# Attention stage: weight-transpose tile shape and the Vector engine's synchronisation around layer-norm statistics and top-k removal

A Trainium2 kernel in raw Bass, reviewed for correctness before it was run.

## The reference

~~~python
import numpy as np
import jax
import jax.numpy as jnp
def _softmax(x, axis=-1):
    return jax.nn.softmax(x, axis=axis)
def _gelu(x):
    return jax.nn.gelu(x, approximate=True)
def _silu(x):
    return jax.nn.silu(x)
def _sigmoid(x):
    return jax.nn.sigmoid(x)
def _layernorm(x, axis=-1, eps=1e-05):
    m = jnp.mean(x, axis=axis, keepdims=True)
    v = jnp.var(x, axis=axis, keepdims=True)
    return (x - m) / jnp.sqrt(v + eps)
def _scatter_add(tgt, idx, src, axis=0):
    return tgt.at[idx].add(src)
def _segment_sum(src, seg, n):
    return jax.ops.segment_sum(src, seg, n)
kernel_name = 'mk_vit_tower_cls_d1_tok_img512_r4_ab0b83'
def setup_inputs(seed: int=0):
    np.random.seed(seed)
    _w = jnp.asarray
    def _rec_inputs():
        import jax
        import jax.numpy as jnp
        _rk = jax.random.key(seed)
        x = 7.57192e-06 + 1.00007 * jax.random.normal(jax.random.fold_in(_rk, 1), (64, 3, 224, 224), jnp.float32)
        cls_tok = 0.02 * jax.random.normal(jax.random.fold_in(_rk, 5), (1, 1, 128), jnp.float32)
        return (x, cls_tok)
    x, cls_tok = _rec_inputs()
    def _L0_tok_setup():
        import jax, jax.numpy as jnp
        import numpy as np
        DEPTH = 4
        HEADS = 8
        DIM = 128
        HID = 256
        P = 16
        IMG = 224
        GRID = IMG // P
        NPATCH = GRID * GRID
        NTOK = NPATCH + 1
        BATCH = 64
        EPS = 1e-05
        def layernorm(x, w, b):
            mu = jnp.mean(x, axis=-1, keepdims=True)
            var = jnp.mean(jnp.square(x - mu), axis=-1, keepdims=True)
            return (x - mu) * jax.lax.rsqrt(var + EPS) * w + b
        key = jax.random.key(seed)
        ks = jax.random.split(key, 12)
        s = 0.02
        inp = {'x': jax.random.normal(ks[0], (BATCH, 3, IMG, IMG), jnp.float32), 'conv_w': jax.random.normal(ks[1], (3 * P * P, DIM), jnp.float32) * s, 'conv_b': jnp.zeros((DIM,), jnp.float32), 'cls_token': jax.random.normal(ks[2], (1, 1, DIM), jnp.float32) * s, 'pos_embed': jax.random.normal(ks[3], (1, NTOK, DIM), jnp.float32) * s, 'ln1_w': jnp.ones((DEPTH, DIM), jnp.float32), 'ln1_b': jnp.zeros((DEPTH, DIM), jnp.float32), 'qkv_w': jax.random.normal(ks[4], (DEPTH, DIM, 3 * DIM), jnp.float32) * s, 'qkv_b': jnp.zeros((DEPTH, 3 * DIM), jnp.float32), 'proj_w': jax.random.normal(ks[5], (DEPTH, DIM, DIM), jnp.float32) * s, 'proj_b': jnp.zeros((DEPTH, DIM), jnp.float32), 'ln2_w': jnp.ones((DEPTH, DIM), jnp.float32), 'ln2_b': jnp.zeros((DEPTH, DIM), jnp.float32), 'fc1_w': jax.random.normal(ks[6], (DEPTH, DIM, HID), jnp.float32) * s, 'fc1_b': jnp.zeros((DEPTH, HID), jnp.float32), 'fc2_w': jax.random.normal(ks[7], (DEPTH, HID, DIM), jnp.float32) * s, 'fc2_b': jnp.zeros((DEPTH, DIM), jnp.float32), 'norm_w': jnp.ones((DIM,), jnp.float32), 'norm_b': jnp.zeros((DIM,), jnp.float32)}
        return inp
    _L0_tok_all = _L0_tok_setup()
    _L0_tok_in = {k: v for k, v in _L0_tok_all.items() if k in ('conv_w', 'conv_b', 'cls_token', 'pos_embed', 'ln1_w', 'ln1_b', 'qkv_w', 'qkv_b', 'proj_w', 'proj_b', 'ln2_w', 'ln2_b', 'fc1_w', 'fc1_b', 'fc2_w', 'fc2_b', 'norm_w', 'norm_b')}
    del _L0_tok_all
    def _L0_attn_setup():
        import jax, jax.numpy as jnp
        import numpy as np
        NUM_HEADS = 8
        TOPK_RATIO = 0.1
        key = jax.random.key(seed)
        ks = jax.random.split(key, 8)
        B, N, D = (1, 128, 128)
        f = lambda k, s, sc=1.0: jax.random.normal(k, s, dtype=jnp.float32) * sc
        return {'x': f(ks[0], (B, N, D)), 'Wq': f(ks[1], (D, D), 0.02), 'Wk': f(ks[2], (D, D), 0.02), 'Wv': f(ks[3], (D, D), 0.02), 'Wo': f(ks[4], (D, D), 0.02), 'pW1': f(ks[5], (64, 1), 0.5), 'pb1': jnp.zeros((64,), jnp.float32), 'pW2': f(ks[6], (1, 64), 0.5), 'pb2': jnp.zeros((1,), jnp.float32)}
    _L0_attn_all = _L0_attn_setup()
    _L0_attn_in = {k: v for k, v in _L0_attn_all.items() if k in ('Wq', 'Wk', 'Wv', 'Wo', 'pW1', 'pb1', 'pW2', 'pb2')}
    del _L0_attn_all
    def _L0_ffn_setup():
        import jax, jax.numpy as jnp
        import numpy as np
        from jax import lax
        N_HEADS = 8
        D_KEYS = 128
        HALF = D_KEYS // 2
        N_KEYS = 64
        TOP_K = 8
        D_MODEL = 128
        def _forward(queries, Wq, bq, keys, w_down, w_up):
            N, T, D = queries.shape
            x = queries.reshape(-1, D)
            q = (x @ Wq + bq).reshape(-1, N_HEADS, D_KEYS)
            q1, q2 = (q[..., :HALF], q[..., HALF:])
            s1 = jnp.einsum('bhc,hnc->bhn', q1, keys[:, 0])
            s2 = jnp.einsum('bhc,hnc->bhn', q2, keys[:, 1])
            s1t, i1 = lax.top_k(s1, TOP_K)
            s2t, i2 = lax.top_k(s2, TOP_K)
            all_scores = (s1t[..., :, None] + s2t[..., None, :]).reshape(-1, N_HEADS, TOP_K * TOP_K)
            all_idx = (i1[..., :, None] * N_KEYS + i2[..., None, :]).reshape(-1, N_HEADS, TOP_K * TOP_K)
            scores, best = lax.top_k(all_scores, TOP_K)
            indices = jnp.take_along_axis(all_idx, best, axis=-1)
            w_d = w_down[indices]
            w_u = w_up[indices]
            inner = jnp.einsum('bd,bhkd->bhk', x, w_d)
            vals = jax.nn.relu(inner) * jax.nn.softmax(scores, axis=-1)
            out = jnp.einsum('bhk,bhkd->bd', vals, w_u)
            return out.reshape(N, T, D)
        key = jax.random.key(seed)
        ks = jax.random.split(key, 6)
        N, T = (2, 256)
        queries = jax.random.normal(ks[0], (N, T, D_MODEL), dtype=jnp.float32)
        Wq = jax.random.normal(ks[1], (D_MODEL, N_HEADS * D_KEYS), dtype=jnp.float32) / np.sqrt(D_MODEL)
        bq = jnp.zeros((N_HEADS * D_KEYS,), dtype=jnp.float32)
        bound = 1.0 / np.sqrt(HALF)
        keys = jax.random.uniform(ks[2], (N_HEADS, 2, N_KEYS, HALF), dtype=jnp.float32, minval=-bound, maxval=bound)
        w_down = jax.random.normal(ks[3], (N_KEYS * N_KEYS, D_MODEL), dtype=jnp.float32) * 0.02
        w_up = jax.random.normal(ks[4], (N_KEYS * N_KEYS, D_MODEL), dtype=jnp.float32) * 0.02
        return {'queries': queries, 'Wq': Wq, 'bq': bq, 'keys': keys, 'w_down': w_down, 'w_up': w_up}
    _L0_ffn_all = _L0_ffn_setup()
    _L0_ffn_in = {k: v for k, v in _L0_ffn_all.items() if k in ('Wq', 'bq', 'keys', 'w_down', 'w_up')}
    del _L0_ffn_all
    return {'x': x, 'cls_tok': cls_tok, 'L0_tok_conv_w': _L0_tok_in['conv_w'], 'L0_tok_conv_b': _L0_tok_in['conv_b'], 'L0_tok_cls_token': _L0_tok_in['cls_token'], 'L0_tok_pos_embed': _L0_tok_in['pos_embed'], 'L0_tok_ln1_w': _L0_tok_in['ln1_w'], 'L0_tok_ln1_b': _L0_tok_in['ln1_b'], 'L0_tok_qkv_w': _L0_tok_in['qkv_w'], 'L0_tok_qkv_b': _L0_tok_in['qkv_b'], 'L0_tok_proj_w': _L0_tok_in['proj_w'], 'L0_tok_proj_b': _L0_tok_in['proj_b'], 'L0_tok_ln2_w': _L0_tok_in['ln2_w'], 'L0_tok_ln2_b': _L0_tok_in['ln2_b'], 'L0_tok_fc1_w': _L0_tok_in['fc1_w'], 'L0_tok_fc1_b': _L0_tok_in['fc1_b'], 'L0_tok_fc2_w': _L0_tok_in['fc2_w'], 'L0_tok_fc2_b': _L0_tok_in['fc2_b'], 'L0_tok_norm_w': _L0_tok_in['norm_w'], 'L0_tok_norm_b': _L0_tok_in['norm_b'], 'L0_attn_Wq': _L0_attn_in['Wq'], 'L0_attn_Wk': _L0_attn_in['Wk'], 'L0_attn_Wv': _L0_attn_in['Wv'], 'L0_attn_Wo': _L0_attn_in['Wo'], 'L0_attn_pW1': _L0_attn_in['pW1'], 'L0_attn_pb1': _L0_attn_in['pb1'], 'L0_attn_pW2': _L0_attn_in['pW2'], 'L0_attn_pb2': _L0_attn_in['pb2'], 'L0_ffn_Wq': _L0_ffn_in['Wq'], 'L0_ffn_bq': _L0_ffn_in['bq'], 'L0_ffn_keys': _L0_ffn_in['keys'], 'L0_ffn_w_down': _L0_ffn_in['w_down'], 'L0_ffn_w_up': _L0_ffn_in['w_up']}
def reference(x, cls_tok, L0_tok_conv_w, L0_tok_conv_b, L0_tok_cls_token, L0_tok_pos_embed, L0_tok_ln1_w, L0_tok_ln1_b, L0_tok_qkv_w, L0_tok_qkv_b, L0_tok_proj_w, L0_tok_proj_b, L0_tok_ln2_w, L0_tok_ln2_b, L0_tok_fc1_w, L0_tok_fc1_b, L0_tok_fc2_w, L0_tok_fc2_b, L0_tok_norm_w, L0_tok_norm_b, L0_attn_Wq, L0_attn_Wk, L0_attn_Wv, L0_attn_Wo, L0_attn_pW1, L0_attn_pb1, L0_attn_pW2, L0_attn_pb2, L0_ffn_Wq, L0_ffn_bq, L0_ffn_keys, L0_ffn_w_down, L0_ffn_w_up):
    import jax
    import jax.numpy as jnp
    def _L0_tok_ref(x, conv_w, conv_b, cls_token, pos_embed, ln1_w, ln1_b, qkv_w, qkv_b, proj_w, proj_b, ln2_w, ln2_b, fc1_w, fc1_b, fc2_w, fc2_b, norm_w, norm_b):
        import jax, jax.numpy as jnp
        import numpy as np
        DEPTH = 4
        HEADS = 8
        DIM = 128
        HID = 256
        P = 16
        IMG = 224
        GRID = IMG // P
        NPATCH = GRID * GRID
        NTOK = NPATCH + 1
        BATCH = 64
        EPS = 1e-05
        def layernorm(x, w, b):
            mu = jnp.mean(x, axis=-1, keepdims=True)
            var = jnp.mean(jnp.square(x - mu), axis=-1, keepdims=True)
            return (x - mu) * jax.lax.rsqrt(var + EPS) * w + b
        B = x.shape[0]
        hd = DIM // HEADS
        scale = hd ** (-0.5)
        patches = x.reshape(B, 3, GRID, P, GRID, P)
        patches = patches.transpose(0, 2, 4, 1, 3, 5).reshape(B, NPATCH, 3 * P * P)
        tok = patches @ conv_w + conv_b
        cls = jnp.broadcast_to(cls_token, (B, 1, DIM))
        h = jnp.concatenate([cls, tok], axis=1) + pos_embed
        for i in range(DEPTH):
            y = layernorm(h, ln1_w[i], ln1_b[i])
            qkv = (y @ qkv_w[i] + qkv_b[i]).reshape(B, NTOK, 3, HEADS, hd)
            qkv = qkv.transpose(2, 0, 3, 1, 4)
            q, k, v = (qkv[0], qkv[1], qkv[2])
            attn = jax.nn.softmax(jnp.einsum('bhnd,bhmd->bhnm', q, k) * scale, axis=-1)
            o = jnp.einsum('bhnm,bhmd->bhnd', attn, v)
            o = o.transpose(0, 2, 1, 3).reshape(B, NTOK, DIM)
            h = h + (o @ proj_w[i] + proj_b[i])
            y = layernorm(h, ln2_w[i], ln2_b[i])
            y = jax.nn.gelu(y @ fc1_w[i] + fc1_b[i], approximate=False)
            h = h + (y @ fc2_w[i] + fc2_b[i])
        return layernorm(h, norm_w, norm_b)
    def _L0_attn_ref(x, Wq, Wk, Wv, Wo, pW1, pb1, pW2, pb2):
        import jax, jax.numpy as jnp
        import numpy as np
        NUM_HEADS = 8
        TOPK_RATIO = 0.1
        B, N, D = x.shape
        H = NUM_HEADS
        dh = D // H
        def heads(y):
            return y.reshape(B, N, H, dh).transpose(0, 2, 1, 3)
        Q = heads(x @ Wq.T)
        K = heads(x @ Wk.T)
        V = heads(x @ Wv.T)
        alpha = jnp.einsum('bhnd,bhsd->bhns', Q, K) * dh ** 0.25
        mag = jnp.abs(alpha)
        hid = jax.nn.silu(jax.lax.stop_gradient(mag)[..., None] * pW1[:, 0] + pb1)
        phase = hid @ pW2[0] + pb2[0]
        re = alpha * jnp.cos(phase)
        im = alpha * jnp.sin(phase)
        babs = jnp.sqrt(re * re + im * im)
        probs = babs / (babs.sum(-1, keepdims=True) + 1e-08)
        k = max(1, int(TOPK_RATIO * N))
        tp, ti = jax.lax.top_k(probs, k)
        tp = tp / (tp.sum(-1, keepdims=True) + 1e-08)
        Vg = jax.vmap(jax.vmap(lambda v, i: v[i]))(V, ti)
        out = jnp.einsum('bhnk,bhnkd->bhnd', tp, Vg)
        out = out.transpose(0, 2, 1, 3).reshape(B, N, D)
        return out @ Wo.T
    def _L0_ffn_ref(queries, Wq, bq, keys, w_down, w_up):
        import jax, jax.numpy as jnp
        import numpy as np
        from jax import lax
        N_HEADS = 8
        D_KEYS = 128
        HALF = D_KEYS // 2
        N_KEYS = 64
        TOP_K = 8
        D_MODEL = 128
        def _forward(queries, Wq, bq, keys, w_down, w_up):
            N, T, D = queries.shape
            x = queries.reshape(-1, D)
            q = (x @ Wq + bq).reshape(-1, N_HEADS, D_KEYS)
            q1, q2 = (q[..., :HALF], q[..., HALF:])
            s1 = jnp.einsum('bhc,hnc->bhn', q1, keys[:, 0])
            s2 = jnp.einsum('bhc,hnc->bhn', q2, keys[:, 1])
            s1t, i1 = lax.top_k(s1, TOP_K)
            s2t, i2 = lax.top_k(s2, TOP_K)
            all_scores = (s1t[..., :, None] + s2t[..., None, :]).reshape(-1, N_HEADS, TOP_K * TOP_K)
            all_idx = (i1[..., :, None] * N_KEYS + i2[..., None, :]).reshape(-1, N_HEADS, TOP_K * TOP_K)
            scores, best = lax.top_k(all_scores, TOP_K)
            indices = jnp.take_along_axis(all_idx, best, axis=-1)
            w_d = w_down[indices]
            w_u = w_up[indices]
            inner = jnp.einsum('bd,bhkd->bhk', x, w_d)
            vals = jax.nn.relu(inner) * jax.nn.softmax(scores, axis=-1)
            out = jnp.einsum('bhk,bhkd->bd', vals, w_u)
            return out.reshape(N, T, D)
        return _forward(queries, Wq, bq, keys, w_down, w_up)
    h = _L0_tok_ref(x, L0_tok_conv_w, L0_tok_conv_b, L0_tok_cls_token, L0_tok_pos_embed, L0_tok_ln1_w, L0_tok_ln1_b, L0_tok_qkv_w, L0_tok_qkv_b, L0_tok_proj_w, L0_tok_proj_b, L0_tok_ln2_w, L0_tok_ln2_b, L0_tok_fc1_w, L0_tok_fc1_b, L0_tok_fc2_w, L0_tok_fc2_b, L0_tok_norm_w, L0_tok_norm_b)
    h = jnp.concatenate([jnp.broadcast_to(cls_tok, (h.shape[0], 1, h.shape[2])), h], axis=1)
    h = h + _L0_attn_ref(_layernorm(h, axis=-1), L0_attn_Wq, L0_attn_Wk, L0_attn_Wv, L0_attn_Wo, L0_attn_pW1, L0_attn_pb1, L0_attn_pW2, L0_attn_pb2)
    h = h + _L0_ffn_ref(_layernorm(h, axis=-1), L0_ffn_Wq, L0_ffn_bq, L0_ffn_keys, L0_ffn_w_down, L0_ffn_w_up)
    return h
_drawn_inputs = setup_inputs
def setup_inputs(seed=0):
    import zlib
    import numpy as np
    out = dict(_drawn_inputs(seed))
    spreads = {'L0_tok_conv_b': (0.0, 0.1),
     'L0_tok_ln1_w': (1.0, 0.6),
     'L0_tok_ln1_b': (0.0, 0.489),
     'L0_tok_qkv_b': (0.0, 0.1),
     'L0_tok_proj_b': (0.0, 0.1),
     'L0_tok_ln2_w': (1.0, 0.6),
     'L0_tok_ln2_b': (0.0, 0.667),
     'L0_tok_fc1_b': (0.0, 0.1),
     'L0_tok_fc2_b': (0.0, 0.1),
     'L0_tok_norm_w': (1.0, 0.2),
     'L0_tok_norm_b': (0.0, 0.1),
     'L0_attn_pb1': (0.0, 0.8),
     'L0_ffn_bq': (0.0, 0.8)}
    factors = {'cls_tok': 8.0,
     'L0_tok_cls_token': 8.0,
     'L0_attn_Wq': 5.531,
     'L0_attn_Wk': 5.282,
     'L0_attn_pW1': 8.0,
     'L0_attn_pW2': 8.0,
     'L0_ffn_Wq': 8.0,
     'L0_ffn_keys': 8.0,
     'L0_ffn_w_down': 8.0,
     'L0_ffn_w_up': 8.0}
    for name, (base, spread) in spreads.items():
        noise = np.random.default_rng([zlib.crc32(name.encode()), seed]).standard_normal(out[name].shape)
        drawn = base * np.exp(spread * noise) if base else spread * noise
        out[name] = jnp.asarray(drawn.astype(out[name].dtype))
    for name, factor in factors.items():
        out[name] = (out[name] * factor).astype(out[name].dtype)
    return out
~~~

## The kernel before

This version passed the check below.

Parts that the change does not touch are left out, as marked.

~~~python
from contextlib import ExitStack
import concourse.bass as bass
from concourse import mybir
ALU = mybir.AluOpType
ACT = mybir.ActivationFunctionType
AX = mybir.AxisListType
F32 = mybir.dt.float32
DIM = 128
HEADS = 8
HD = DIM // HEADS
HID = 256
PATCHES = 196
TOK = PATCHES + 1
C = 99
W = 2 * C
KC = 3 * 16 * 16 // 128
G = 4
EPS = 1e-5
PARTS = 3
QPARTS, KPARTS = (0, 0, 0, 1, 1, 2), (0, 1, 2, 0, 1, 0)
STACK = len(QPARTS) * HD
QW, KW, VW, PW, F1W, F2W = 0, 128, 256, 384, 640, 896
VB, PB, F2B = 1152, 1280, 1408
LN1W, LN1B, LN2W, LN2B, QB, KB, F1B = 1536, 1537, 1538, 1539, 1540, 1541, 1542
NW = 1544
# ... lines 26 to 39 left out
def build_tower(nc, ctx, B, DEPTH, x_in, base_in, convw_in, layer_in, h, ident):
    NG = B // G
    sb = lambda name, shape: ctx.enter_context(nc.sbuf_tensor(name, shape, F32))
    sem = lambda name: ctx.enter_context(nc.semaphore(name))
    XB = 3
    with ExitStack() as c2:
        xbuf = c2.enter_context(nc.sbuf_tensor("xbuf", [128, XB, KC, W], F32))
        convw = c2.enter_context(nc.sbuf_tensor("convw", [128, KC, DIM], F32))
        base = c2.enter_context(nc.sbuf_tensor("base", [C, 2, 2, DIM], F32))
        emb = [c2.enter_context(nc.psum_tensor(f"emb{i}", [C, 2, DIM], F32)) for i in range(2)]
# ... lines 50 to 84 left out
    NPAIR = 2
    with ExitStack() as c2:
        sb = lambda name, shape, dt=F32: c2.enter_context(nc.sbuf_tensor(name, shape, dt))
# ... lines 88 to 110 left out
        PAIR = [c2.enter_context(nc.psum_tensor(f"PAIR{i}", [C, 2, 512], F32)) for i in range(NPAIR)]
        FR = [c2.enter_context(nc.psum_tensor(f"FR{i}", [128, 512], F32)) for i in range(2)]
        WK = [c2.enter_context(nc.psum_tensor(f"WK{i}", [128, 512], F32)) for i in range(2)]
        EARLY = 2
        FRONT_AT = {(2, 2): 0, (3, 0): 1, (3, 3): 2}
# ... lines 116 to 141 left out
        SEAT = {"S": 0, "ST": 1}
# ... lines 143 to 155 left out
        stats_done = [Count(sem(f"stats_done{n}"), 2 * G) for n in range(2)]
        mv_done = [Count(sem(f"mv_done{n}"), 1) for n in range(2)]
        veps_done = [Count(sem(f"veps_done{n}"), 1) for n in range(2)]
        rstd_done = [Count(sem(f"rstd_done{n}"), 1) for n in range(2)]
# ... lines 160 to 264 left out
        def _(pe):
            pe.wait_ge(filled, 6)
            def turn_norm(ps, it, n, a, done):
                for j in (2 * a, 2 * a + 1):
                    upto(pe, z_done[n], it, j + 1)
                    for c in range(2):
                        mm = nc.tensor.transpose(ps[:, (j % 2) * W + c * C:(j % 2) * W + c * C + C], z[:, n, j, c, :], ident[0:C, 0:C])
                mm.then_inc(done, 1)
            def rows(ps, a, src, col, done):
                for j in (2 * a, 2 * a + 1):
                    for c in range(2):
# ... lines 276 to 279 left out
            def front(f, piece):
# ... lines 281 to 286 left out
                for name, col in (("q", QW), ("k", KW)):
                    nc.tensor.matmul(ffree(pe, f, name, a)[:, 0:2 * W], wts[:, col:col + 128], yT[:, 0, 2 * a:2 * a + 2, :],
                                     start=True, stop=True).then_inc(is_fready(name, a), 1)
                rows(ffree(pe, f, "v", a), a, yT[:, 0], VW, is_fready("v", a))
            def scores(f, par, j, p):
                if p == 0 and j % 2 == 0:
# ... lines 293 to 299 left out
            def scores_transposed(it, f, par, j, p):
# ... lines 301 to 303 left out
                for hh in range(2):
                    for kc in range(2):
                        mm = nc.tensor.matmul(ps[:, hh, kc * W:kc * W + W], ks[:, par, 2 * p + hh, j, kc * C:kc * C + C],
                                              qs[:, par, 2 * p + hh, j, :], start=True, stop=True)
                mm.then_inc(pair_ready[SEAT["ST"]].sem, 1)
            def attend(it, f, par, j, half):
# ... lines 310 to 314 left out
                seat_taken(pe, it, "ST", j, 2 * half + 1)
                for kc in range(2):
                    keys = C if kc == 0 else TOK - C
                    for g in range(4):
                        hd = 4 * half + g
                        mm = nc.tensor.matmul(ps[32 * g:32 * g + 32, half * W:half * W + W], vaug[0:keys, par, j, kc, hd, :],
                                              probs[0:keys, hd // 2, hd % 2, kc, :], start=(kc == 0), stop=(kc == 1),
                                              skip_group_check=True)
                mm.then_inc(av_half.sem if half == 0 else is_ready("av", j, 0), 1)
            def turn(it, j):
                ps = free(pe, it, "turn", j)
                taken(pe, it, "av", j, 0)
                for qc in range(2):
                    for half in range(2):
                        n = 2 * qc + half
                        mm = nc.tensor.transpose(ps[0:C, n * 128:n * 128 + 128], oraw[:, j % 2, half, qc * C:qc * C + C], ident[:])
                mm.then_inc(is_ready("turn", j), 1)
            def turn_max(f, j):
# ... lines 333 to 347 left out
            for it, f, img, next_img, par in steps(pe, layer_front, lambda f, par: maxima(f, par, range(EARLY, G))):
                for step in plan:
# ... lines 350 to 366 left out
                    elif what == "oT":
                        ps = free(pe, it, "oT", a)
                        for j in (2 * a, 2 * a + 1):
                            taken(pe, it, "turn", j)
                            for c in range(2):
                                mm = nc.tensor.transpose(ps[:, (j % 2) * W + c * C:(j % 2) * W + c * C + C], o[:, j, c, :], ident[0:C, 0:C])
                        mm.then_inc(is_ready("oT", a), 1)
                    elif what == "proj":
                        taken(pe, it, "oT", a)
                        rows(free(pe, it, "proj", a), a, oT, PW, is_ready("proj", a))
                    elif what == "ln2":
                        turn_norm(free(pe, it, "ln2", a), it, 1, a, is_ready("ln2", a))
# ... lines 379 to 397 left out
        def _(act):
            A = nc.scalar
# ... lines 400 to 462 left out
        def _(dve):
            V = nc.vector
            V.memset(ks[STACK:STACK + PARTS], 1.0).then_inc(filled, 1)
            V.memset(vaug[:, :, :, :, :, 0:HD + 1], 1.0).then_inc(filled, 1)
            V.memset(vaug[:, :, :, :, :, HD + 1:32], 0.0).then_inc(filled, 1)
            V.tensor_copy(identb[:], ident[:]).then_inc(filled, 1)
            def statistics(it, img, n):
                for j in range(G):
# ... lines 471 to 474 left out
                for j in range(G):
                    for c in range(2):
                        agg = V.bn_aggr(mv[:, n, j, c, :], stats[:, n, j, c, :])
                agg.then_inc(mv_done[n].sem, 1)
            def normalise(it, img, n):
                upto(dve, rstd_done[n], it, 1)
# ... lines 481 to 563 left out
        def _(pool):
            P = nc.gpsimd
# ... lines 566 to 568 left out
            def deviations(it, n):
                upto(pool, mv_done[n], it, 1)
                pool.sem_inc(spare, 1)
                P.tensor_scalar(rstd[:, n], mv[:, n, :, :, 1], EPS, None, ALU.add).then_inc(veps_done[n].sem, 1)
# ... lines 573 to 608 left out
def build_norm(nc, B, normw_in, cls_in, h):
    with ExitStack() as ctx:
        sb = lambda name, shape: ctx.enter_context(nc.sbuf_tensor(name, shape, F32))
        sem = lambda name: ctx.enter_context(nc.semaphore(name))
# ... lines 613 to 619 left out
        stats_done = Count(sem("n_stats_done"), 2 * G)
        mv_done = Count(sem("n_mv_done"), 1)
        veps_done = Count(sem("n_veps_done"), 1)
        rstd_done = Count(sem("n_rstd_done"), 1)
# ... lines 624 to 635 left out
        def _(dve):
            def statistics(it, img):
# ... lines 638 to 642 left out
                for j in range(G):
                    for c in range(2):
                        agg = nc.vector.bn_aggr(mv[:, j, c, :], stats[:, j, c, :])
                agg.then_inc(mv_done.sem, 1)
            dve.wait_ge(loaded, 16)
            statistics(0, 0)
# ... lines 649 to 666 left out
        def _(pool):
            nc.gpsimd.memset(neghalf[:], -0.5).then_inc(filled, 1)
            pool.wait_ge(filled, 1)
            with pool.Fori(0, B // G + 1) as it:
                pool.wait_ge(mv_done.sem, mv_done.after(it, 1))
                pool.sem_inc(spare, 1)
                nc.gpsimd.tensor_scalar(rstd[:], mv[:, :, :, 1], EPS, None, ALU.add).then_inc(veps_done.sem, 1)
                pool.wait_ge(veps_done.sem, veps_done.after(it, 1))
                nc.gpsimd.tensor_tensor(rstd[:], rstd[:], neghalf[:], ALU.pow).then_inc(rstd_done.sem, 1)
AQ, AK, AV, AO = 0, 128, 256, 384
AMASK = 640
ANW = 648
TOPK = W // 10
SEG = 2 * HEADS
ROWS = HEADS * W
AT = -(-ROWS // 128)
AU = -(-AT // 2)
def build_attention(nc, B, attw_in, h, ident):
    rows = [min(128, ROWS - 128 * t) for t in range(AT)]
    tiles_of = [range(2 * u, min(2 * u + 2, AT)) for u in range(AU)]
    halves = (range(0, (AT + 1) // 2), range((AT + 1) // 2, AT))
    last_unit = [-(-(W * (hd + 1)) // 256) for hd in range(HEADS)]
    with ExitStack() as ctx:
        sb = lambda name, shape: ctx.enter_context(nc.sbuf_tensor(name, shape, F32))
        sem = lambda name: ctx.enter_context(nc.semaphore(name))
        wts = sb("a_wts", [128, ANW])
        stats = sb("a_stats", [C, 2, 6])
        mv = sb("a_mv", [C, 2, 2])
        rstd = sb("a_rstd", [C, 2])
        nmean = sb("a_nmean", [C, 2])
        shift = sb("a_shift", [C, 2])
        neghalf = sb("a_neghalf", [C, 2])
        z = sb("a_z", [C, 2, DIM])
        zT = sb("a_zT", [128, W])
        qm = sb("a_qm", [128, HEADS, W])
        kT = sb("a_kT", [128, W])
        v = sb("a_v", [C, 2, 2, 144])
        mag = sb("a_mag", [128, 2, AT, W])
        left = sb("a_left", [128, 2, AT, W])
        total = sb("a_total", [128, 2, AT])
        top = sb("a_top", [128, AT, 24])
        small = sb("a_small", [128, 4, AT])
        wgt = sb("a_wgt", [128, AT, W])
        wT = sb("a_wT", [C, 2, ROWS])
        oT = sb("a_oT", [128, 2, W])
        SC = [ctx.enter_context(nc.psum_tensor(f"a_SC{i}", [128, 512], F32)) for i in range(2)]
        WT = [ctx.enter_context(nc.psum_tensor(f"a_WT{i}", [C, 512], F32)) for i in range(2)]
        OT = ctx.enter_context(nc.psum_tensor("a_OT", [128, 512], F32))
        PR = ctx.enter_context(nc.psum_tensor("a_PR", [C, 512], F32))
        ZK = ctx.enter_context(nc.psum_tensor("a_ZK", [128, 512], F32))
        QV = ctx.enter_context(nc.psum_tensor("a_QV", [128, 512], F32))
        z_ps, k_ps = ZK[:, 0:W], ZK[:, 256:256 + W]
        q_ps, v_ps = QV[:, 0:W], QV[0:C, 256:512]
        q_rows = qm[:].rearrange("p h w -> p (h w)")
        loaded, spare, filled = sem("a_loaded"), sem("a_spare"), sem("a_filled")
        stats_done = Count(sem("a_stats_done"), 2)
        mv_done = Count(sem("a_mv_done"), 1)
        nmean_done = Count(sem("a_nmean_done"), 1)
        veps_done = Count(sem("a_veps_done"), 1)
        rstd_done = Count(sem("a_rstd_done"), 1)
        shift_done = Count(sem("a_shift_done"), 1)
        z_done = Count(sem("a_z_done"), 1)
        z_turned = Count(sem("a_z_turned"), 1)
        zT_done = Count(sem("a_zT_done"), 1)
        q_ready = Count(sem("a_q_ready"), 1)
        q_taken = Count(sem("a_q_taken"), 1)
        k_ready = Count(sem("a_k_ready"), 1)
        k_taken = Count(sem("a_k_taken"), 1)
        v_ready = Count(sem("a_v_ready"), 1)
        v_taken = Count(sem("a_v_taken"), 1)
        scores_ready = Count(sem("a_scores_ready"), AU)
        mag_done = Count(sem("a_mag_done"), AU)
        found = Count(sem("a_found"), 6)
        cleared = Count(sem("a_cleared"), 6)
        blanked = Count(sem("a_blanked"), 1)
        coef_done = Count(sem("a_coef_done"), 4)
        kept = Count(sem("a_kept"), 1)
        scaled = Count(sem("a_scaled"), 1)
        wT_ready = Count(sem("a_wT_ready"), AU)
        wT_taken = Count(sem("a_wT_taken"), AU)
        av_done = Count(sem("a_av_done"), HEADS)
        oT_taken = Count(sem("a_oT_taken"), 1)
        proj_ready = Count(sem("a_proj_ready"), 1)
        added = Count(sem("a_added"), 1)
        start(nc)
        block = ctx.enter_context(nc.Block())
        steps = lambda eng: eng.Fori(0, B // 2)
        def upto(eng, count, n, k):
            eng.wait_ge(count.sem, count.after(n, k))
        @block.sync
        def _(sp):
            sp.dma_start(wts[:], attw_in).then_inc(loaded, 16)
        @block.tensor
        def _(pe):
            def front(n):
                upto(pe, z_done, n, 1)
                upto(pe, k_taken, n, 0)
                for c in range(2):
                    mm = nc.tensor.transpose(z_ps[:, c * C:c * C + C], z[:, c, :], ident[0:C, 0:C])
                mm.then_inc(z_turned.sem, 1)
                upto(pe, zT_done, n, 1)
                upto(pe, v_taken, n, 0)
                nc.tensor.matmul(q_ps, wts[:, AQ:AQ + 128], zT[:], start=True, stop=True).then_inc(q_ready.sem, 1)
                nc.tensor.matmul(k_ps, wts[:, AK:AK + 128], zT[:], start=True, stop=True).then_inc(k_ready.sem, 1)
                upto(pe, q_taken, n, 1)
                upto(pe, k_taken, n, 1)
                for u in range(AU):
                    if u >= 2:
                        upto(pe, mag_done, n, u - 1)
                    for t in tiles_of[u]:
                        mm = nc.tensor.matmul(SC[u % 2][0:rows[t], t % 2 * W:t % 2 * W + W],
                                              q_rows[:, 128 * t:128 * t + rows[t]], kT[:], start=True, stop=True)
                    mm.then_inc(scores_ready.sem, 1)
            def values(n):
                for c in range(2):
                    mm = nc.tensor.matmul(v_ps[:, c * 128:c * 128 + 128], zT[:, c * C:c * C + C], wts[:, AV:AV + 128],
                                          start=True, stop=True)
                mm.then_inc(v_ready.sem, 1)
            def turn(n, u):
                if u >= 2:
                    upto(pe, wT_taken, n, u - 1)
                for t in tiles_of[u]:
                    for kc in range(2):
                        at = (t % 2 * 2 + kc) * 128
                        mm = nc.tensor.transpose(WT[u % 2][:, at:at + rows[t]], wgt[0:rows[t], t, kc * C:kc * C + C],
                                                 ident[0:rows[t], 0:rows[t]])
                mm.then_inc(wT_ready.sem, 1)
            def attend(n, par, hd):
                g, half = hd % 4, hd // 4
                upto(pe, wT_taken, n, last_unit[hd])
                for kc in range(2):
                    mm = nc.tensor.matmul(OT[32 * g:32 * g + 32, half * W:half * W + W],
                                          v[:, par, kc, HD * hd:HD * hd + 32], wT[:, kc, W * hd:W * hd + W],
                                          start=(kc == 0), stop=(kc == 1))
                mm.then_inc(av_done.sem, 1)
            def back(n, par):
                upto(pe, scaled, n, 1)
                upto(pe, v_taken, n, 1)
                upto(pe, oT_taken, n, 0)
                for u in range(AU + 1):
                    if u < AU:
                        turn(n, u)
                    for hd in range(HEADS):
                        if last_unit[hd] == u:
                            attend(n, par, hd)
                upto(pe, oT_taken, n, 1)
                upto(pe, added, n, 0)
                for c in range(2):
                    for half in range(2):
                        mm = nc.tensor.matmul(PR[:, c * 128:c * 128 + 128], oT[:, half, c * C:c * C + C],
                                              wts[:, AO + 128 * half:AO + 128 * half + 128],
                                              start=(half == 0), stop=(half == 1))
                mm.then_inc(proj_ready.sem, 1)
            pe.wait_ge(loaded, 16)
            for n in range(2):
                front(n)
                values(n)
            with steps(pe) as it:
                for par in range(2):
                    n = it * 2 + par
                    front(n + 2)
                    back(n, par)
                    values(n + 2)
        @block.scalar
        def _(act):
            def normalise(n, img):
                upto(act, shift_done, n, 1)
                act.sem_inc(spare, 1)
                for c in range(2):
                    zz = nc.scalar.activation(z[:, c, :], h[:, img, c, :], ACT.Identity, scale=rstd[:, c:c + 1],
                                              bias=shift[:, c:c + 1])
                zz.then_inc(z_done.sem, 1)
            def front(n, par):
                upto(act, z_turned, n, 1)
                upto(act, v_ready, n, 0)
                nc.scalar.copy(zT[:], z_ps).then_inc(zT_done.sem, 1)
                upto(act, q_ready, n, 1)
                for hd in range(HEADS):
                    cp = nc.scalar.activation(qm[:, hd], q_ps, ACT.Identity, scale=wts[:, AMASK + hd:AMASK + hd + 1])
                cp.then_inc(q_taken.sem, 1)
                upto(act, k_ready, n, 1)
                nc.scalar.copy(kT[:], k_ps).then_inc(k_taken.sem, 1)
            def magnitudes(n, par):
                for u in range(AU):
                    upto(act, scores_ready, n, u + 1)
                    for t in tiles_of[u]:
                        r = rows[t]
                        ab = nc.scalar.activation(mag[0:r, par, t, :], SC[u % 2][0:r, t % 2 * W:t % 2 * W + W], ACT.Abs,
                                                  accum_out=total[0:r, par, t:t + 1])
                    ab.then_inc(mag_done.sem, 1)
            def values(n, par):
                upto(act, v_ready, n, 1)
                nc.scalar.copy(v[:, par, :, 0:DIM], v_ps.rearrange("p (n d) -> p n d", d=DIM)).then_inc(v_taken.sem, 1)
            def back(n):
                for u in range(AU):
                    upto(act, wT_ready, n, u + 1)
                    k, r = len(tiles_of[u]), rows[tiles_of[u][-1]]
                    nc.scalar.copy(wT[:, :, 256 * u:256 * u + (k - 1) * 128 + r].rearrange("p k (t r) -> p k t r", t=k),
                                   WT[u % 2][:, 0:256 * k].rearrange("p (t k r) -> p k t r", t=k, k=2)[:, :, :, 0:r]
                                   ).then_inc(wT_taken.sem, 1)
                upto(act, av_done, n, HEADS)
                upto(act, proj_ready, n, 0)
                act.sem_inc(spare, 1)
                nc.scalar.copy(oT[:].rearrange("p k w -> p (k w)"), OT[:, 0:2 * W]).then_inc(oT_taken.sem, 1)
            act.wait_ge(loaded, 16)
            act.wait_ge(filled, 6)
            for n in range(2):
                normalise(n, n)
                front(n, n)
                magnitudes(n, n)
                values(n, n)
            with steps(act) as it:
                for par in range(2):
                    n = it * 2 + par
                    normalise(n + 2, (n + 2) % B)
                    front(n + 2, par)
                    upto(act, kept, n, 1)
                    act.sem_inc(spare, 1)
                    magnitudes(n + 2, par)
                    back(n)
                    values(n + 2, par)
        @block.vector
        def _(dve):
            V = nc.vector
            def measure(n, img):
                upto(dve, mv_done, n, 0)
                for c in range(2):
                    V.bn_stats(stats[:, c, :], h[:, img, c, :]).then_inc(stats_done.sem, 1)
            def statistics(n):
                upto(dve, stats_done, n, 2)
                upto(dve, shift_done, n, 0)
                dve.sem_inc(spare, 1)
                for c in range(2):
                    agg = V.bn_aggr(mv[:, c, :], stats[:, c, :])
                agg.then_inc(mv_done.sem, 1)
            def find(n, src, r):
                for half in range(2):
                    if r:
                        upto(dve, cleared, n, 2 * r - 1 + half)
                    dve.sem_inc(spare, 1)
                    for t in halves[half]:
                        mx = V.max(top[0:rows[t], t, 8 * r:8 * r + 8], src[0:rows[t], t, :])
                    mx.then_inc(found.sem, 1)
            def take_out(n, par, src, r, tiles, half=None):
                for t in tiles:
                    mr = V.match_replace(left[0:rows[t], par, t, :], top[0:rows[t], t, 8 * r:8 * r + 8], src[0:rows[t], t, :], 0.0)
                if half is not None:
                    mr.then_inc(cleared.sem, 1)
            def both_halves(n, par, src, r):
                for half in range(2):
                    upto(dve, found, n, 2 * r + 1 + half)
                    dve.sem_inc(spare, 1)
                    take_out(n, par, src, r, halves[half], half)
            def pick(n, par, next_img, first=False):
                upto(dve, mag_done, n, AU)
                find(n, mag[:, par], 0)
                if not first:
                    upto(dve, kept, n - 1, 0)
                both_halves(n, par, mag[:, par], 0)
                find(n, left[:, par], 1)
                both_halves(n, par, left[:, par], 1)
                find(n, left[:, par], 2)
                measure(n + 2, next_img)
                upto(dve, found, n, 6)
                upto(dve, scaled, n, 0)
                dve.sem_inc(spare, 1)
                V.memset(top[:, :, TOPK:24], 0.0).then_inc(blanked.sem, 1)
                V.tensor_reduce(small[:, 0:1, :].rearrange("p o s -> p (o s)"), top[:, :, 0:TOPK], axis=AX.X, op=ALU.add
                                ).then_inc(coef_done.sem, 1)
                V.tensor_scalar(small[:, 1, :], total[:, par, :], 1e-8, 1e-8, ALU.add, ALU.mult).then_inc(coef_done.sem, 1)
                statistics(n + 2)
                upto(dve, blanked, n, 1)
                take_out(n, par, left[:, par], 2, halves[0][:3])
                upto(dve, coef_done, n, 2)
                V.tensor_tensor(small[:, 2, :], small[:, 0, :], small[:, 1, :], ALU.add).then_inc(coef_done.sem, 1)
                take_out(n, par, left[:, par], 2, halves[0][3:], 0)
                upto(dve, coef_done, n, 3)
                V.reciprocal(small[:, 3, :], small[:, 2, :]).then_inc(coef_done.sem, 1)
                take_out(n, par, left[:, par], 2, halves[1], 1)
            V.memset(v[:], 0.0).then_inc(filled, 1)
            V.memset(mag[:, :, AT - 1, :], 0.0).then_inc(filled, 1)
            V.memset(left[:, :, AT - 1, :], 0.0).then_inc(filled, 1)
            V.memset(total[:, :, AT - 1:AT], 0.0).then_inc(filled, 1)
            V.memset(top[:, AT - 1, :], 0.0).then_inc(filled, 1)
            dve.wait_ge(filled, 6)
            for n in range(2):
                measure(n, n)
                statistics(n)
            pick(0, 0, 2, first=True)
            with steps(dve) as it:
                for par in range(2):
                    n = it * 2 + par
                    pick(n + 1, 1 - par, (n + 3) % B)
                    upto(dve, proj_ready, n, 1)
                    hp = h[:, bass.ds(n, 1), :, :].rearrange("p i c d -> p (i c d)")
                    V.tensor_tensor(hp, hp, PR[:, 0:2 * DIM], ALU.add).then_inc(added.sem, 1)
                    upto(dve, added, n, 1)
                    dve.sem_inc(spare, 1)
        @block.gpsimd
        def _(pool):
            def deviations(n):
                upto(pool, mv_done, n, 1)
                upto(pool, z_done, n, 0)
                pool.sem_inc(spare, 1)
                nc.gpsimd.tensor_scalar(nmean[:], mv[:, :, 0], -1.0, None, ALU.mult).then_inc(nmean_done.sem, 1)
                nc.gpsimd.tensor_scalar(rstd[:], mv[:, :, 1], EPS, None, ALU.add).then_inc(veps_done.sem, 1)
                upto(pool, veps_done, n, 1)
                nc.gpsimd.tensor_tensor(rstd[:], rstd[:], neghalf[:], ALU.pow).then_inc(rstd_done.sem, 1)
                upto(pool, nmean_done, n, 1)
                upto(pool, rstd_done, n, 1)
                nc.gpsimd.tensor_tensor(shift[:], nmean[:], rstd[:], ALU.mult).then_inc(shift_done.sem, 1)
            def weigh(n, par):
                upto(pool, coef_done, n, 4)
                upto(pool, cleared, n, 6)
                pool.sem_inc(spare, 1)
                nc.gpsimd.tensor_tensor(wgt[:], mag[:, par], left[:, par], ALU.subtract).then_inc(kept.sem, 1)
                upto(pool, kept, n, 1)
                nc.gpsimd.tensor_tensor(wgt[:], wgt[:], small[:, 3:4, :].rearrange("p o s -> p s o").to_broadcast([128, AT, W]),
                                        ALU.mult).then_inc(scaled.sem, 1)
            nc.gpsimd.memset(neghalf[:], -0.5).then_inc(filled, 1)
            pool.wait_ge(filled, 6)
            deviations(0)
            deviations(1)
            deviations(2)
            weigh(0, 0)
            with steps(pool) as it:
                for par in range(2):
                    n = it * 2 + par
                    deviations(n + 3)
                    upto(pool, wT_ready, n, AU)
                    weigh(n + 1, 1 - par)
FK = 64
TK = 8
NP = 32
TG = 36
GROUPS = ((0, 32), (32, 64), (64, C))
UNIT = 16
def build_ffn(nc, B, ffnq_in, ffnk_in, ffnb_in, iota_in, wdown_in, wup_in, h, ident):
    BF16 = mybir.dt.bfloat16
    U32 = mybir.dt.uint32
    R = SEG * TK
    units = []
    for g, (t0, t1) in enumerate(GROUPS):
        for t in range(t0, t1, UNIT):
            units.append((g, t, min(t + UNIT, t1)))
    per_group = [sum(1 for u in units if u[0] == g) for g in range(len(GROUPS))]
    with ExitStack() as ctx:
        sb = lambda name, shape, dt=F32: ctx.enter_context(nc.sbuf_tensor(name, shape, dt))
        sem = lambda name: ctx.enter_context(nc.semaphore(name))
        bank = lambda name: ctx.enter_context(nc.psum_tensor(name, [128, 512], F32))
        wd = sb("f_wd", [DIM, NP, 128])
        wu = sb("f_wu", [128, NP, DIM])
        wc = sb("f_wc", [128, 2 * HEADS * FK])
        bc = sb("f_bc", [C, 2 * HEADS * FK])
        iota = sb("f_iota", [128, 128, TG], BF16)
        stats = sb("f_stats", [C, 2, 6])
        mv = sb("f_mv", [C, 2, 2])
        rstd = sb("f_rstd", [C, 2])
        neghalf = sb("f_neghalf", [C, 2])
        z = sb("f_z", [C, 2, DIM])
        zT = sb("f_zT", [128, 2, W])
        sc = sb("f_sc", [C, 2, HEADS, 2, FK])
        top = sb("f_top", [C, SEG, 2, TK])
        topi = sb("f_topi", [C, SEG, 2, TK], U32)
        topf = sb("f_topf", [C, SEG, 2, TK])
        pairs = sb("f_pairs", [C, SEG, TK, TK])
        best = sb("f_best", [C, SEG, TK])
        besti = sb("f_besti", [C, SEG, TK], U32)
        rank = sb("f_rank", [C, 2, SEG, TK], U32)
        rankf = sb("f_rankf", [C, 2, SEG, TK])
        pick = sc[:].rearrange("p c h s k -> p (c h s k)").rearrange("p (d s k a) -> p d s k a", d=2, s=SEG, k=TK)
        got = sb("f_got", [C, 2, SEG, TK])
        goti = sb("f_goti", [C, 3, R], U32)
# ... lines 1040 to 1048 left out
        WK = [bank(f"f_WK{i}") for i in range(2)]
        IN = [bank(f"f_IN{i}") for i in range(2)]
        AA = [bank(f"f_AA{i}") for i in range(2)]
        OT = bank("f_OT")
        BK = OT[:, 256:512]
        SLOTS = (AA, IN)
# ... lines 1055 to 1061 left out
        stats_done = Count(sem("f_stats_done"), 2)
        mv_done = Count(sem("f_mv_done"), 1)
        veps_done = Count(sem("f_veps_done"), 1)
        rstd_done = Count(sem("f_rstd_done"), 1)
# ... lines 1066 to 1094 left out
        with ExitStack() as c2:
            qt = c2.enter_context(nc.sbuf_tensor("f_qt", [FK, 2 * HEADS, DIM], F32))
            kt = c2.enter_context(nc.sbuf_tensor("f_kt", [FK, 2 * HEADS, FK], F32))
            bt = c2.enter_context(nc.sbuf_tensor("f_bt", [FK, 2 * HEADS, C], F32))
            numbers = c2.enter_context(nc.sbuf_tensor("f_numbers", [128, 128], F32))
# ... lines 1100 to 1122 left out
            def _(dve):
                for n in range(4):
                    dve.wait_ge(comp_ready, n + 1)
                    src = (IN + AA)[n]
                    dst = (wc, bc)[n // 2]
                    rows = (128, C)[n // 2]
                    nc.vector.tensor_copy(dst[:, (n % 2) * 512:(n % 2) * 512 + 512], src[0:rows, :]).then_inc(comp_taken, 1)
                dve.wait_ge(big_loaded, 48)
                nc.vector.tensor_copy(iota[:], numbers[:].rearrange("p (i o) -> p i o", o=1).to_broadcast([128, 128, TG]))
# ... lines 1132 to 1140 left out
        def _(pe):
            def scores(fr, par):
                ps = free(pe, fr, "z")
                upto(pe, z_done, fr, 1)
                for c in range(2):
                    mm = nc.tensor.transpose(ps[:, c * C:c * C + C], z[:, c, :], ident[0:C, 0:C])
                mm.then_inc(work_ready[place["z"][0]].sem, 1)
                taken(pe, fr, "z")
# ... lines 1149 to 1153 left out
            def turn_cols(fr):
                ps = free(pe, fr, "idx")
                upto(pe, cols_done, fr, 1)
                for k in range(3):
                    mm = nc.tensor.transpose(ps[:, k * C:k * C + C], cols[:, k, :], ident[0:C, 0:C])
                mm.then_inc(work_ready[place["idx"][0]].sem, 1)
            def inner(n, par):
# ... lines 1161 to 1187 left out
            with steps(pe) as it:
                for par in range(2):
# ... lines 1190 to 1203 left out
                    for c in range(2):
                        mm = nc.tensor.transpose(BK[0:C, c * 128:c * 128 + 128], outT[:, c * C:c * C + C], ident[:])
                    mm.then_inc(back_ready.sem, 1)
        @block.scalar
# ... lines 1208 to 1233 left out
        def _(dve):
            V = nc.vector
# ... lines 1236 to 1246 left out
            def statistics(fr, img):
# ... lines 1248 to 1251 left out
                for c in range(2):
                    agg = V.bn_aggr(mv[:, c, :], stats[:, c, :])
                agg.then_inc(mv_done.sem, 1)
            def normalise(fr, img):
                upto(dve, rstd_done, fr, 1)
# ... lines 1257 to 1404 left out
        def _(pool):
            def deviations(fr):
                upto(pool, mv_done, fr, 1)
                pool.sem_inc(spare, 1)
                nc.gpsimd.tensor_scalar(rstd[:], mv[:, :, 1], EPS, None, ALU.add).then_inc(veps_done.sem, 1)
# ... lines 1410 to 1433 left out
def build(nc, B, DEPTH, x_in, base_in, convw_in, layer_in, ident_in, normw_in, cls_in, attw_in, ffnq_in, ffnk_in, ffnb_in, iota_in, wdown_in, wup_in, out):
    with ExitStack() as ctx:
        h = ctx.enter_context(nc.sbuf_tensor("h", [C, B, 2, DIM], F32))
        ident = ctx.enter_context(nc.sbuf_tensor("ident", [128, 128], F32))
        ident_loaded = ctx.enter_context(nc.semaphore("ident_loaded"))
        with nc.Block() as block:
            @block.sync
            def _(sp):
                sp.dma_start(ident[:], ident_in).then_inc(ident_loaded, 16)
                sp.wait_ge(ident_loaded, 16)
        with ExitStack() as c2:
            build_tower(nc, c2, B, DEPTH, x_in, base_in, convw_in, layer_in, h, ident)
        build_norm(nc, B, normw_in, cls_in, h)
        build_attention(nc, B, attw_in, h, ident)
        build_ffn(nc, B, ffnq_in, ffnk_in, ffnb_in, iota_in, wdown_in, wup_in, h, ident)
        with ExitStack() as c2:
            stored = c2.enter_context(nc.semaphore("stored"))
# ... lines 1451 to 1459 left out
def lay_out(inputs, B):
# ... lines 1461 to 1474 left out
    L = g("qkv_w").shape[0]
# ... lines 1476 to 1492 left out
    a = lambda n: np.asarray(inputs["L0_attn_" + n])
    at = np.zeros((128, ANW), f)
    at[:, AQ:AQ + 128], at[:, AK:AK + 128], at[:, AV:AV + 128] = a("Wq").T, a("Wk").T, a("Wv").T
    for hd in range(HEADS):
        gr, half = hd % 4, hd // 4
        at[32 * gr:32 * gr + HD, AO + 128 * half:AO + 128 * half + 128] = a("Wo").T[HD * hd:HD * hd + HD]
        at[HD * hd:HD * hd + HD, AMASK + hd] = 2.0
    q = lambda n: np.asarray(inputs["L0_ffn_" + n])
    SH = 2 * HEADS
# ... lines 1502 to 1507 left out
    return {"ffnq_in": fq, "ffnk_in": fk, "ffnb_in": fb, "iota_in": iota, "wdown_in": np.ascontiguousarray(wd),
            "wup_in": np.ascontiguousarray(wu), "normw_in": normw, "cls_in": cls, "attw_in": at, "x_in": x, "base_in": np.ascontiguousarray(base), "convw_in": np.ascontiguousarray(cw),
            "layer_in": wt, "ident_in": np.eye(128, dtype=f)}
def kernel(**inputs):
    import concourse.bacc as bacc
    from concourse.bass_utils import run_bass_kernel_spmd
    B = inputs["x"].shape[0]
    arrays = lay_out(inputs, B)
    nc = bacc.Bacc("TRN2", target_bir_lowering=False, num_devices=1)
    aps = {name: nc.dram_tensor(name, a.shape, mybir.dt.from_np(a.dtype), kind="ExternalInput").ap()
           for name, a in arrays.items()}
    out = nc.dram_tensor("out", (B, W, DIM), F32, kind="ExternalOutput").ap()
# ... lines 1520 to 1522 left out
~~~

## The change

The edit tidies the attention stage. All 13 tiles of the weight matrix are transposed at the same full 128-row shape, relying on zero padding in the last tile, so no per-tile slice of the identity is needed. The Vector engine drops a wait on its own earlier `bn_aggr` before it refills `stats`. The third top-k removal gets the same `sem_inc(spare, 1)` separator after its wait that the first two rounds already use.

~~~diff
--- before.py
+++ after.py
@@ -787,10 +787,9 @@
                     upto(pe, wT_taken, n, u - 1)
                 for t in tiles_of[u]:
                     for kc in range(2):
                         at = (t % 2 * 2 + kc) * 128
-                        mm = nc.tensor.transpose(WT[u % 2][:, at:at + rows[t]], wgt[0:rows[t], t, kc * C:kc * C + C],
-                                                 ident[0:rows[t], 0:rows[t]])
+                        mm = nc.tensor.transpose(WT[u % 2][:, at:at + 128], wgt[:, t, kc * C:kc * C + C], ident[:])
                 mm.then_inc(wT_ready.sem, 1)
             def attend(n, par, hd):
                 g, half = hd % 4, hd // 4
                 upto(pe, wT_taken, n, last_unit[hd])
@@ -888,9 +887,8 @@
         @block.vector
         def _(dve):
             V = nc.vector
             def measure(n, img):
-                upto(dve, mv_done, n, 0)
                 for c in range(2):
                     V.bn_stats(stats[:, c, :], h[:, img, c, :]).then_inc(stats_done.sem, 1)
             def statistics(n):
                 upto(dve, stats_done, n, 2)
@@ -935,8 +933,9 @@
                                 ).then_inc(coef_done.sem, 1)
                 V.tensor_scalar(small[:, 1, :], total[:, par, :], 1e-8, 1e-8, ALU.add, ALU.mult).then_inc(coef_done.sem, 1)
                 statistics(n + 2)
                 upto(dve, blanked, n, 1)
+                dve.sem_inc(spare, 1)
                 take_out(n, par, left[:, par], 2, halves[0][:3])
                 upto(dve, coef_done, n, 2)
                 V.tensor_tensor(small[:, 2, :], small[:, 0, :], small[:, 1, :], ALU.add).then_inc(coef_done.sem, 1)
                 take_out(n, par, left[:, par], 2, halves[0][3:], 0)
~~~

## The check

The check is the build for the chip, then a run in the instruction-level simulator with its race detector on. The run must end, and the outputs must be finite and agree with the reference within bounds. The ways it can end:

A. it passes
B. a data race: two accesses to the same memory (SBUF, PSUM or DRAM) that nothing orders, a PSUM bank conflict among them
C. a semaphore race: a wait that different increments can meet, or an increment or clear that is not ordered with a wait and can change what the wait sees
D. deadlock or hang: instructions wait on each other for ever, whether the build finds the cycle, the simulator stops, or the run times out
E. NaN or inf turns up in an output or on the way
F. wrong values: finite, but they differ from the reference by more than the check allows
G. a read of memory that was never written or still holds another tile's data, or an access out of bounds
H. the build refuses the kernel: no space, an operand or instruction that the hardware rules do not allow, or a check of the builder such as low-precision accumulation
I. the chip stops the program with an error

## The review, before the run

**Full-height transpose.** `ROWS` = 8·198 = 1584, so `AT` = 13, `rows[12]` = 48 and `AU` = 7. Only tile 12 changes shape: `wgt[:, 12, ...]` now contributes rows 48..127.
- Those rows come from `tensor_tensor(wgt[:], mag[:, par], left[:, par], ALU.subtract)`, which covers all 128 partitions.
- `mag`, `left`, `total` and `top` are each memset to 0 for tile `AT - 1`. ACT and DVE later write only `0:rows[t]` of these, plus the zero memset of `top`.
- In the padding, `small[:, 1]` = (0 + 1e-8)·1e-8 = 1e-16 and `small[:, 0]` = 0. The reciprocal is 1e16 and 0·1e16 = 0. The values are written, finite and zero.

**WT bounds and reuse.** For tile 12, `at` is 0 or 128 and the writes end at column 256 of 512. The output is [99, 128] from a [128, 99] input with a 128×128 identity, which is legal. ACT still copies only `0:r` with r = 48, so `wT` is unchanged.
- Unit 6 reuses `WT[0]` after `wT_taken` reaches 6 for that image, so unit 4 has been copied.
- `turn(n + 1, 0)` has no wait of its own. `attend` for head 7 has already waited on `last_unit[7]` = ceil(1584/256) = 7, so all copies are finished.

**wgt ordering.** PE waits `scaled`; Pool waits `upto(pool, wT_ready, n, AU)` before rewriting. The extra rows fall under the same pair.

**Added `sem_inc(spare, 1)`.** Nothing in the code shown waits on `spare`, and the instruction cannot block. The `blanked` wait stays in front of it. No deadlock or semaphore race arises.

**Removed `upto(dve, mv_done, n, 0)`.** `stats` is a single buffer, `[C, 2, 6]`. `bn_stats` of image n overwrites what `bn_aggr` of image n−1 reads, both on DVE.
- Steady state: `measure(n + 2)` in `pick(n)` follows `bn_aggr(n + 1)` in `pick(n - 1)`. Between them DVE waits `coef_done` 3, posted by a `tensor_tensor` issued after that `bn_aggr`, and then several `found` and `cleared` values. The kernel already relies on a later increment covering earlier instructions of the same engine: only the last `bn_aggr` or `max` of a group increments. These trips remain ordered.
- `pick(0, 0, 2, first=True)`: the `found` waits come before `measure(2)`, so `bn_aggr(1)` is covered.
- Prologue: `for n in range(2): measure(n, n); statistics(n)`. After `bn_aggr(0)`, c = 0 and 1, the next DVE instruction is `bn_stats(stats[:, 0, :], ...)` for image 1. The old wait was for the `mv_done` increment of image 0. Now no semaphore lies between the read and the overwrite. The `shift_done` and `stats_done` waits of `statistics(1)` come after the writes.

That write-after-read rests on DVE program order alone. The Trainium skill's Vector engine page says that the pipeline drain does not make a same-engine read-after-write safe, and that an instruction which is not held can start early. An in-order stream would probably read the old values in time, so wrong numbers are unlikely. A detector that demands a semaphore edge between conflicting accesses would still report it. The visible code orders its same-engine conflicts with semaphores (`veps_done`, `kept`, `blanked`, `found`), and no unordered DVE write-after-read elsewhere shows that the detector tolerates one.

**Other counts.** `stats_done` still gains 2 per image and is waited at 2 per image. `mv_done` still gains 1 per image and Pool still waits on it. The `mv` overwrite remains guarded by `upto(dve, shift_done, n, 0)`.

**Least trusted place:** the prologue's second `measure`, against the first `statistics`, on `a_stats`.

Chances: A 39, B 53, C 1, D 1, E 1, F 2, G 1, H 1, I 1.

Forecast: B

## The result

The version failed with a data race.

~~~text
RaceCondition: Single-core race (core 0)
WRITE(a_stats) without proper synchronization with prior op READ(a_stats) which is DVE instruction #6622, but this WRITE is only synchronized with DVE instructions through #6621.
Prior Instruction I-5660 : DVE BNStatsAggregate out=[dt.float32@a_mv_set:[[4, 99], [1, 2]]] in=[dt.float32@a_stats_set:[[12, 99], [1, 6]]] 
Current Instruction I-5662 : DVE BNStats out=[dt.float32@a_stats_set:[[12, 99], [1, 6]]] in=[dt.float32@h_set+256:[[16384, 99], [1, 128]]]  update:S[a_stats_done]++1
~~~

## The repair

A later version passed the same check. Against the failing version:

~~~diff
--- before.py
+++ after.py
@@ -882,18 +882,19 @@
                     upto(act, kept, n, 1)
                     act.sem_inc(spare, 1)
                     magnitudes(n + 2, par)
                     back(n)
                     values(n + 2, par)
         @block.vector
         def _(dve):
             V = nc.vector
             def measure(n, img):
+                upto(dve, mv_done, n, 0)
                 for c in range(2):
                     V.bn_stats(stats[:, c, :], h[:, img, c, :]).then_inc(stats_done.sem, 1)
             def statistics(n):
                 upto(dve, stats_done, n, 2)
                 upto(dve, shift_done, n, 0)
                 dve.sem_inc(spare, 1)
                 for c in range(2):
                     agg = V.bn_aggr(mv[:, c, :], stats[:, c, :])
                 agg.then_inc(mv_done.sem, 1)
~~~

## Why

**The fault.** The change removed `upto(dve, mv_done, n, 0)` from `measure`. `stats` is one buffer, `sb("a_stats", [C, 2, 6])`, used again for every image. `bn_stats` fills it and `bn_aggr` reads it, both on the Vector engine.

**Order of events.** In the prologue, `for n in range(2): measure(n, n); statistics(n)`, the Vector engine issues the following.

1. For n = 0, `bn_stats` runs for c = 0 and c = 1. It then waits on `stats_done` for both and runs `bn_aggr` for c = 0 and c = 1. Only the last of these increments `mv_done`.
2. For n = 1, `bn_stats(stats[:, c, :], h[:, img, c, :])` follows at once. Nothing between it and the two `bn_aggr` reads is a wait on anything issued after that `stats_done` wait.

The message names this spot. The prior operation reads `a_stats_set` with no offset and writes `a_mv_set` with no offset, so it is `bn_aggr` for c = 0. The current operation reads `h_set+256`. `h` is `[C, B, 2, DIM]`, so one image is 2·128 = 256 elements per partition, and +256 is image 1, c = 0. The names agree as well: I-5660 is `bn_aggr` c = 0, which leaves I-5661 for c = 1, and I-5662 is the next `bn_stats`.

The detector numbers the read #6622 and finds the write synchronised only through #6621. The read is thus one number past what the detector counts as synchronised. Which instruction #6621 is, the message does not say.

`statistics(1)` does hold a wait that would have ordered the pair. `upto(dve, shift_done, n, 0)` needs Pool's work on image 0, and that work waits on `mv_done`. But this wait comes after the two `bn_stats` writes, which is too late.

**The repair.** It puts `upto(dve, mv_done, n, 0)` back as the first line of `measure`. The body of `Count` is left out. From its use, `after(1, 0)` with one increment per image asks for the increment on `bn_aggr` c = 1 of image 0. Waiting for it covers the earlier `bn_aggr` c = 0 too, since the detector counts synchronisation "through" an instruction number. At n = 0 the wait is met at once. This is a true completion edge between the reads and the overwrite, so it cures the missing order and does not merely hide it.

**What had no part in it.** The repaired version keeps the 128-row transposes and the added `dve.sem_inc(spare, 1)`, and it passed. Neither caused the failure.

**Where the wait is needed.** By the code, only the prologue's second `measure` lacks another edge. In `pick(0, ...)`, the `found` waits precede `measure(2)` and cover `bn_aggr` of image 1. In later picks, the preceding pick waits on `coef_done` 3, posted by a `tensor_tensor` issued after the `bn_aggr` in question. A version with the wait only in the prologue is not run. The result printed is a single report, from the prologue, so it does not itself show that the loop trips were clean.

## On a chip

Harm on a chip is unlikely but not shown either way. This is a write after a read on one engine, with one other Vector instruction between each read and the write over the same half of `stats`. The Trainium skill's page "VectorE: DVE Perf Modes" measures stale data between two Vector instructions only for a read after a write, and reports that one intervening Vector instruction removes it; for the order seen here nothing is measured, so this is inference.

## The review in hindsight

The forecast was B, and the place it trusted least was the one reported: the prologue's second `measure` against the first `statistics`, on `a_stats`. The deciding step was to go through the uses of `stats` separately. The loop trips and `pick(0, ...)` were closed with `coef_done` and `found`. The prologue was left with "Now no semaphore lies between the read and the overwrite."

The review also saw that the `shift_done` and `stats_done` waits of `statistics(1)` come after the writes and so cannot help. It rightly kept apart whether the values would be wrong, which it thought unlikely, from whether the detector would demand an edge.

It found the transposes and the added `sem_inc` safe, and the repaired version, which keeps both, passed. It says that unit 6 reuses `WT[0]` after `wT_taken` reaches 6 for that image, and `upto(pe, wT_taken, n, u - 1)` asks for five of that image's copies. Five copies cover units 0 to 4, so its conclusion that unit 4 has been copied stands.

## What to carry to other kernels

Before a wait that looks redundant is removed because producer and consumer share an engine, find another semaphore edge or an explicit drain for every place the buffer is reused, the prologue as well as the steady loop. A wait that the loop body makes superfluous can be the only edge in the prologue, where fewer instructions lie between one trip and the next. A later wait that would cover the read counts only if it stands before the overwrite. This race detector did not accept program order on the Vector engine alone as ordering a write after a read.
